# Transformer block: look-ahead masked attention, then gated FFN with spline-decoded weights

A Trainium2 kernel in raw Bass, and a series of changes to it. Each change is traced through the code, then its result is given.

The kernel runs 16 sequences of 256 tokens in eight turns of two, and every engine walks the same sorted list `STEPS`, taking the steps that name work for it. At the start it decodes the three FFN weight matrices from spline control points in the "ws" steps and splits weights into high and low parts. Each turn normalises `X`, projects queries and keys, takes row maxima in "s1", forms exponentials in "sc", and then runs the output projection and the gated FFN. Four single PSUM banks and two pairs of banks are handed from step to step by `places`, and the tensor engine waits on the semaphore of the step that last used a bank. SBUF buffers are reused between turns behind counting semaphores, and every transfer is issued from the sync queue.

## The inputs

The reference program's inputs, by name, type and shape:

~~~text
L0_attn_x: float32 [16, 256, 256]
L0_attn_wq: float32 [256, 256]
L0_attn_wk: float32 [256, 256]
L0_attn_wv: float32 [256, 256]
L0_attn_wo: float32 [256, 256]
L0_ffn_gate_cp: float32 [2033]
L0_ffn_up_cp: float32 [2033]
L0_ffn_down_cp: float32 [2033]
~~~

## The kernel

This version passes the check below.

~~~python
from contextlib import ExitStack
import numpy as np
import concourse.bass as bass
from concourse import mybir
F32 = mybir.dt.float32
F32R = mybir.dt.float32r
BF16 = mybir.dt.bfloat16
ALU = mybir.AluOpType
ACT = mybir.ActivationFunctionType
AX = mybir.AxisListType
B, S, D = 16, 256, 256
H, DH = 16, 16
INTER = 1024
WINDOW = 32
AHEAD = WINDOW // 2
EPS = 1e-5
SCALE = DH ** -0.5
NEG = -1e30
LOWEST = -3e38
SEQS = 2
T = SEQS * S
TURNS = B // SEQS
TT = T // 128
KB = D // 128
IB = INTER // 128
NP = H // 2
NG = H // 4
J1 = 128 - AHEAD
W1 = S - J1
W0 = 128 + AHEAD
SW = S + W1
STACK = 64
MROW = 3 * DH
DMA = 16
COMPRESSION = 128.9
NW = INTER * D
NC = max(16, int(NW / COMPRESSION))
NQ = NW // 128
TAPS, POWERS = 5, 4
CHUNKS = 3 * NQ // 512
def spline_grid():
    step = (NC - 1.0) / (NW - 1.0)
    first = np.clip(np.floor(np.arange(NQ) * 128 * step).astype(np.int64), 0, NC - 2)
    psi = np.arange(NQ) * 128 * step - first - 1.0
    return step, first, psi
STEP, FIRST, PSI = spline_grid()
COLUMNS = (np.arange(NQ).reshape(INTER, KB).T.reshape(-1), np.arange(NQ).reshape(D, IB).T.reshape(-1))
COLUMNS = (COLUMNS[0], COLUMNS[0], COLUMNS[1])
def spline_tables():
    p = np.arange(128) * STEP
    smooth = 0.5 * np.array([[0, 0, 2, 0, 0], [0, -1, 0, 1, 0], [-1, 4, -5, 2, 0], [-1, 3, -3, 1, 0]], np.float64)
    jump = 0.5 * np.array([[1, -2, 0, 2, -1], [1, -4, 6, -4, 1]], np.float64)
    binomial = ((1, 0, 0, 0), (1, 1, 0, 0), (1, 2, 1, 0), (1, 3, 3, 1))
    rows = np.zeros((3, 32, 2, 128), np.float64)
    for r in range(TAPS):
        for j in range(POWERS):
            for part, table in ((0, jump), (1, smooth)):
                for k in range(j, len(table)):
                    rows[:, r * POWERS + j, part] += table[k, r] * binomial[k][j] * p ** (k - j)
    rows[2] *= 0.5
    powers = np.zeros((3, 32, NQ), np.float64)
    for m in range(3):
        for j in range(POWERS):
            powers[m, j:TAPS * POWERS:POWERS] = PSI[COLUMNS[m]] ** j
    over = np.maximum(PSI[None, :] + p[:, None], 0.0) ** 2
    return (rows.reshape(96, -1).astype(np.float32), powers.reshape(96, -1).astype(np.float32),
            over.astype(np.float32))
PERIOD = 62.0
def steps_of_turn():
    out = [("x", 0, -59), ("la", 0, -55), ("la", 1, -53.5), ("lb", 0, -53), ("lb", 1, -52),
           ("zt", 0, -50), ("zt", 1, -48.5), ("ld", 0, -31), ("mt", 0, -5.5), ("ld", 1, -2.5), ("v", 0, 2),
           ("v", 1, 3.5), ("xr", 0, 8), ("xr", 1, 20), ("mt", 1, 25.5)]
    out += [("qk", i, -45 + 3 * i) for i in range(4)]
    for s in range(SEQS):
        out += [("s1", s * NP + p, 31 * s - 26 + 2.6 * p) for p in range(NP)]
        out += [("sc", s * NP + p, 31 * s + 3.9 * p) for p in range(NP)]
        out += [("ot", 2 * s, 31 * s + 34), ("ot", 2 * s + 1, 31 * s + 35.2), ("on", s, 31 * s + 38),
                ("wo", s, 31 * s + 41), ("ma", s, 31 * s + 43.5), ("mb", s, 31 * s + 45.5)]
    out += [("av", g, 7.8 * g + 8.1) for g in range(2 * NG)]
    out += [("z2", 0, 77.5), ("z2", 1, 80)]
    out += [("ga", ib, 83 + 3.7 * ib) for ib in range(IB)]
    out += [("up", ib, 84.85 + 3.7 * ib) for ib in range(IB)]
    out += [("ic", ib, 86.4 + 3.7 * ib) for ib in range(IB)]
    out += [("dn", i, 116 + 2.9 * i) for i in range(2 * TT)]
    out += [("y", 0, 128.5), ("y", 1, 140)]
    return out
def all_steps():
    out = [(t * PERIOD + at, what, t, n) for t in range(TURNS) for what, n, at in steps_of_turn()]
    out += [(-70, "raw", 0, 0), (-51, "split", 0, 0), (-47, "tap", 0, 0)]
    out += [((-33, -30.5, -28)[u] if u < 3 else -27 + 6.5 * (u - 2), "ws", 0, u) for u in range(CHUNKS)]
    return [i[1:] for i in sorted(out, key=lambda i: i[0])]
STEPS = all_steps()
def count_steps():
    seen, out = {}, {}
    for what, t, n in STEPS:
        seen[what] = seen.get(what, 0) + 1
        out[what, t, n] = seen[what]
    return out
COUNT = count_steps()
def nth(what, t, n):
    return COUNT[what, t, n] if t >= 0 else 0
RING = ("zt", "qk", "v", "mt", "av", "ot", "on", "wo", "z2", "ga", "up", "dn")
PAIRS = ("s1", "sc", "ws")
def places(kinds, banks):
    at = {i: k for k, i in enumerate(STEPS)}
    free, had, bank, before = [-1] * banks, [None] * banks, {}, {}
    for k, (what, t, n) in enumerate(STEPS):
        if what in kinds and not (what == "dn" and n % 4):
            b = min(range(banks), key=lambda i: free[i])
            assert free[b] < k, (what, t, n)
            bank[what, t, n], before[what, t, n] = b, had[b]
            had[b] = what, t, n
            free[b] = at["y", t, n // 4] if what == "dn" else k
    return bank, before
RING_BANK, RING_BEFORE = places(RING, 4)
PAIR_BANK, PAIR_BEFORE = places(PAIRS, 2)
BEFORE = {**RING_BEFORE, **PAIR_BEFORE}
def build(nc, x, wqk, wv, wo, points, powers, rows, over, ident, masks, out):
    ctx = ExitStack()
    with ctx:
        def sb(name, shape, dt=F32):
            return ctx.enter_context(nc.sbuf_tensor(name, shape, dt))
        def sem(name):
            return ctx.enter_context(nc.semaphore(name))
        ID = sb("ID", [128, 128])
        MASK = sb("MASK", [128, W0 + S], BF16)
        WQKh = sb("WQKh", [128, KB, 2 * D], F32R)
        WQKl = sb("WQKl", [128, KB, 2 * D], F32R)
        WV = sb("WV", [128, KB, 2 * D], F32R)
        WO = sb("WO", [128, KB, 2 * D], F32R)
        WGUh = sb("WGUh", [128, 2, KB, INTER], F32R)
        WGUl = sb("WGUl", [128, 2, KB, INTER], F32R)
        WD = sb("WD", [128, IB, 2 * D], F32R)
        X = sb("X", [128, TT, D])
        X1 = [sb(f"X1{i}", [128, TT, D]) for i in range(2)]
        Z = sb("Z", [128, TT, D])
        ST, MV, VE, RSTD = ([sb(f"{n}{i}", [128, TT] + w) for i in range(2)]
                            for n, w in (("ST", [6]), ("MV", [2]), ("VE", []), ("RSTD", [])))
        HALF = sb("HALF", [128, SEQS])
        ZT = sb("ZT", [128, 2, KB, T], F32R)
        YT = sb("YT", [128, 2, KB, T], F32R)
        OTT = sb("OTT", [128, 2, KB, S], F32R)
        QM = sb("QM", [128, SEQS, NP, S], F32R)
        KS = sb("KS", [128, SEQS, NP, S], F32R)
        QKS = [sb(f"QKS{i}", [128, 2, T], F32R) for i in range(3)]
        V = sb("V", [128, TT, H, 2, DH])
        M = sb("M", [128, SEQS, 2, H])
        P = sb("P", [128, 2, 4, SW])
        OT = sb("OT", [128, NG, S])
        R = sb("R", [128, TT, H])
        MT = sb("MT", [H, S], F32R)
        STAGED = [q[:, :, :] for q in QKS] + [
            X[:, :, :].rearrange("p j d -> p (j d)").rearrange("p (a t) -> p a t", a=2).bitcast(F32R)]
        RAW = P[:, :, :, :].rearrange("p a b c -> p (a b c)")
        with ExitStack() as early:
            TAP = early.enter_context(nc.sbuf_tensor("TAP", [96, NQ], F32))
            POWER = early.enter_context(nc.sbuf_tensor("POWER", [96, NQ], F32))
            OVER = early.enter_context(nc.sbuf_tensor("OVER", [128, NQ], F32))
            W = early.enter_context(nc.sbuf_tensor("W", [128, 4, 512], F32))
            ROWS = early.enter_context(nc.sbuf_tensor("ROWS", [96, 2, 128], F32))
        IN = sb("IN", [128, IB, 2, T], F32R)
        GU = sb("GU", [128, 2, T])
        ring = [ctx.enter_context(nc.psum_tensor(f"ring{i}", [128, 512], F32)) for i in range(4)]
        pairs = [ctx.enter_context(nc.psum_tensor(f"pair{i}", [128, 2, 512], F32)) for i in range(2)]
        const_loaded, raw_loaded, points_loaded, x_loaded = map(sem, (
            "const_loaded", "raw_loaded", "points_loaded", "x_loaded"))
        qk_loaded, m_loaded = ([sem(f"{n}{s}") for s in range(SEQS)] for n in ("qk_loaded", "m_loaded"))
        xr_loaded, y_stored = ([[sem(f"{n}{i}{s}") for s in range(SEQS)] for i in range(2)]
                               for n in ("xr_loaded", "y_stored"))
        filled, raw_high, raw_low, tapped, ws_over, ws_sum, ws_high, ws_low = map(sem, (
            "filled", "raw_high", "raw_low", "tapped", "ws_over", "ws_sum", "ws_high", "ws_low"))
        zt_made, qk_made, v_made, s1_made, mt_made, sc_made, av_made, ot_made, on_made, wo_made, z2_made = map(sem, (
            "zt_made", "qk_made", "v_made", "s1_made", "mt_made", "sc_made", "av_made", "ot_made", "on_made",
            "wo_made", "z2_made"))
        ga_made, up_made, dn_made, ws_made = map(sem, ("ga_made", "up_made", "dn_made", "ws_made"))
        zt_high, qk_high, v_done, exp_done, av_done, on_high, z2_high, tanh_done, in_high = map(sem, (
            "zt_high", "qk_high", "v_done", "exp_done", "av_done", "on_high", "z2_high", "tanh_done", "in_high"))
        zt_low, qk_low, max_done, mt_done, recip_done, ot_done, on_low, wo_done, z2_low, ga_done, up_done, y_done = map(
            sem, ("zt_low", "qk_low", "max_done", "mt_done", "recip_done", "ot_done", "on_low", "wo_done", "z2_low",
                  "ga_done", "up_done", "y_done"))
        stats_done, mean_done, var_done, rstd_done, norm_done = ([sem(f"{n}{i}") for i in range(2)] for n in (
            "stats_done", "mean_done", "var_done", "rstd_done", "norm_done"))
        sel_done, in_low = map(sem, ("sel_done", "in_low"))
        N_QK, N_M = 12 * DMA, 2 * DMA
        def emptied(step):
            what, t, n = step
            if what == "dn":
                return y_done, nth("y", t, n // 4)
            done = {"zt": zt_low, "qk": qk_low, "v": v_done, "mt": mt_done, "av": av_done, "ot": ot_done, "on": on_low,
                    "wo": wo_done, "z2": z2_low, "ga": ga_done, "up": up_done, "s1": max_done, "sc": exp_done,
                    "ws": ws_sum}[what]
            return done, nth(*step)
        def bank(what, t, n):
            return ring[RING_BANK[what, t, n - n % 4 if what == "dn" else n]]
        def pair(what, t, n):
            return pairs[PAIR_BANK[what, t, n]]
        def halves(bk):
            return bk[:].rearrange("p (k t) -> p k t", k=2)
        def seq(buf, part, s):
            return buf[:, part, :, s * S:(s + 1) * S]
        def raw(i, n):
            return RAW[:, i * KB * D:(i + n) * KB * D].rearrange("p (k c) -> p k c", k=KB)
        def spline_part(u, part):
            m, j = divmod(u, 4)
            if m < 2:
                return (WGUh, WGUl)[part][:, m, j // 2, j % 2 * 512:(j % 2 + 1) * 512]
            return WD[:, 2 * j:2 * j + 2, part * D:(part + 1) * D]
        def spline_over(u):
            m, j = divmod(u, 4)
            if m < 2:
                return OVER[:].rearrange("p (o k) -> p k o", k=KB)[:, j // 2, j % 2 * 512:(j % 2 + 1) * 512]
            return OVER[:].rearrange("p (h i) -> p i h", i=IB)[:, 2 * j:2 * j + 2, :]
        def shaped(ap, u):
            return ap if u < 8 else ap.rearrange("p (a n) -> p a n", a=2)
        block = ctx.enter_context(nc.Block())
        @block.sync
        def _(sp):
            def tokens(dram, t, s, n):
                a = t * T + s * S
                return dram[a:a + n, :].rearrange("(j p) d -> p j d", p=128)
            for what, t, n in STEPS:
                if what == "raw":
                    sp.dma_start(X[:], tokens(x, 0, 0, T)).then_inc(x_loaded, DMA)
                    sp.dma_start(ID[:], ident).then_inc(const_loaded, DMA)
                    sp.dma_start(raw(0, 2), wqk.rearrange("(k p) c -> p k c", p=128)).then_inc(raw_loaded, DMA)
                    sp.dma_start(raw(2, 1), wv.rearrange("(k p) c -> p k c", p=128)).then_inc(raw_loaded, DMA)
                    sp.dma_start(raw(3, 1), wo.rearrange("(k p) c -> p k c", p=128)).then_inc(raw_loaded, DMA)
                    sp.dma_start(MASK[:], masks).then_inc(const_loaded, DMA)
                    for dst, src in ((TAP, points), (POWER, powers), (OVER, over)):
                        sp.dma_start(dst[:], src).then_inc(points_loaded, DMA)
                    sp.dma_start(ROWS[:], rows.rearrange("r (a p) -> r a p", a=2)).then_inc(points_loaded, DMA)
                elif what == "x" and t:
                    if t:
                        sp.wait_ge(zt_made, nth("zt", t - 1, 1))
                    if t:
                        sp.wait_ge(qk_loaded[0], N_QK * t)
                    if t:
                        sp.wait_ge(qk_loaded[1], N_QK * t)
                    sp.dma_start(X[:], tokens(x, t, 0, T)).then_inc(x_loaded, DMA)
                elif what == "ld":
                    sp.wait_ge(filled, 4)
                    if t:
                        sp.wait_ge(sc_made, nth("sc", t - 1, n * NP + NP - 1))
                    sp.wait_ge(qk_low, nth("qk", t, 3))
                    for i in range(4):
                        w, a = divmod(i, 2)
                        hi, lo = (STAGED[i][:, part, n * S:(n + 1) * S].bitcast(F32) for part in range(2))
                        dst, parts = ((QM, (hi, lo, hi)), (KS, (hi, hi, lo)))[w]
                        for k, src in enumerate(parts):
                            r = STACK * a + DH * k
                            sp.dma_start(dst[r:r + DH, n, :, :].bitcast(F32), src).then_inc(qk_loaded[n], DMA)
                elif what == "mt":
                    sp.wait_ge(mt_done, nth("mt", t, n))
                    for a in range(2):
                        r = STACK * a + MROW
                        sp.dma_start(QM[r:r + 1, n, :, :].bitcast(F32),
                                     MT[a * NP:(a + 1) * NP, :].bitcast(F32)).then_inc(m_loaded[n], DMA)
                elif what == "xr":
                    if t >= 2:
                        sp.wait_ge(y_stored[t % 2][n], DMA * (t // 2))
                    sp.dma_start(X1[t % 2][:, 2 * n:2 * n + 2, :], tokens(x, t, n, S)).then_inc(xr_loaded[t % 2][n], DMA)
                elif what == "y":
                    sp.wait_ge(y_done, nth("y", t, n))
                    sp.dma_start(tokens(out, t, n, S), X1[t % 2][:, 2 * n:2 * n + 2, :]).then_inc(y_stored[t % 2][n], DMA)
            for i in range(2):
                for s in range(SEQS):
                    sp.wait_ge(y_stored[i][s], DMA * TURNS // 2)
        @block.gpsimd
        def _(pool):
            nc.gpsimd.memset(HALF[:], -0.5).then_inc(filled, 1)
            pool.wait_ge(filled, 1)
            nc.gpsimd.memset(KS[32:64, :, :, :].bitcast(F32), -1.0).then_inc(filled, 1)
            pool.wait_ge(filled, 2)
            nc.gpsimd.memset(KS[96:128, :, :, :].bitcast(F32), -1.0).then_inc(filled, 1)
            pool.wait_ge(filled, 3)
            nc.gpsimd.memset(V[:, :, :, 1, :], 1.0).then_inc(filled, 1)
            pool.wait_ge(filled, 4)
            for what, t, n in STEPS:
                if what in ("la", "ma"):
                    i = 0 if what == "la" else 1
                    j = slice(2 * n, 2 * n + 2)
                    pool.wait_ge(var_done[i], nth(what, t, n))
                    nc.gpsimd.tensor_tensor(RSTD[i][:, j], VE[i][:, j], HALF[:], ALU.pow).then_inc(rstd_done[i], 1)
                elif what == "ws":
                    pool.wait_ge(ws_high, n + 1)
                    nc.gpsimd.tensor_tensor(spline_part(n, 1), shaped(W[:, n % 4, :], n), spline_part(n, 0).bitcast(F32),
                                            ALU.subtract).then_inc(ws_low, 1)
                elif what == "sc" and n % 2:
                    k = n // 2 % 2
                    pool.wait_ge(exp_done, nth("sc", t, n))
                    nc.gpsimd.affine_select(out=P[:, k, :, 0:J1], in_=P[:, k, :, 0:J1], pattern=[[0, 4], [1, J1]],
                                            compare_op=ALU.is_ge, fill=0.0, base=AHEAD,
                                            channel_multiplier=-1).then_inc(sel_done, 1)
                    nc.gpsimd.affine_select(out=P[:, k, :, S:S + 128], in_=P[:, k, :, S:S + 128],
                                            pattern=[[0, 4], [1, 128]], compare_op=ALU.is_ge, fill=0.0,
                                            base=J1 + AHEAD - 128, channel_multiplier=-1).then_inc(sel_done, 1)
                elif what == "ic":
                    pool.wait_ge(in_high, nth("ic", t, n))
                    nc.gpsimd.tensor_tensor(IN[:, n, 1, :], GU[:, n % 2, :], IN[:, n, 0, :].bitcast(F32),
                                            ALU.subtract).then_inc(in_low, 1)
        @block.scalar
        def _(act):
            copy = lambda dst, src: nc.scalar.activation(dst, src, ACT.Copy)
            for what, t, n in STEPS:
                if what == "split":
                    act.wait_ge(raw_loaded, 3 * DMA)
                    copy(WQKh[:], raw(0, 2)).then_inc(raw_high, 1)
                    copy(WV[:, :, 0:D], raw(2, 1)).then_inc(raw_high, 1)
                    copy(WO[:, :, 0:D], raw(3, 1)).then_inc(raw_high, 1)
                elif what == "ws":
                    act.wait_ge(ws_sum, n + 1)
                    copy(spline_part(n, 0), shaped(W[:, n % 4, :], n)).then_inc(ws_high, 1)
                elif what == "zt":
                    act.wait_ge(zt_made, nth("zt", t, n))
                    if t:
                        act.wait_ge(v_made, nth("v", t - 1, 1))
                    copy(seq(ZT, 0, n), halves(bank(what, t, n))).then_inc(zt_high, 1)
                elif what == "qk":
                    act.wait_ge(qk_made, nth("qk", t, n))
                    if t:
                        act.wait_ge(qk_loaded[0], N_QK * t)
                    if t:
                        act.wait_ge(qk_loaded[1], N_QK * t)
                    copy(STAGED[n][:, 0, :], bank(what, t, n)[:]).then_inc(qk_high, 1)
                elif what == "v":
                    act.wait_ge(filled, 4)
                    act.wait_ge(v_made, nth("v", t, n))
                    if t:
                        act.wait_ge(av_made, nth("av", t - 1, 2 * NG - 1))
                    for j in range(2):
                        i = copy(V[:, 2 * n + j, :, 0, :],
                                 bank(what, t, n)[:, j * D:(j + 1) * D].rearrange("p (h c) -> p h c", c=DH))
                    i.then_inc(v_done, 1)
                elif what == "sc":
                    g = n // 2
                    act.wait_ge(sc_made, nth("sc", t, n))
                    if n % 2 == 0 and (g >= 2 or t):
                        act.wait_ge(av_made, nth("av", t, g - 2) if g >= 2 else nth("av", t - 1, 2 * NG - 2 + g))
                    if t == 0 and n == 0:
                        act.wait_ge(raw_low, 3)
                    nc.scalar.activation(P[:, g % 2, 2 * (n % 2):2 * (n % 2) + 2, :], pair(what, t, n)[:, :, 0:SW],
                                         ACT.Exp, scale=SCALE).then_inc(exp_done, 1)
                elif what == "av":
                    act.wait_ge(av_made, nth("av", t, n))
                    if n == 0:
                        if t:
                            act.wait_ge(ot_made, nth("ot", t - 1, 3))
                    elif n == NG:
                        act.wait_ge(ot_made, nth("ot", t, 1))
                    copy(OT[:, n % NG, :], bank(what, t, n)[:, 0:S]).then_inc(av_done, 1)
                elif what == "on":
                    act.wait_ge(on_made, nth("on", t, n))
                    if t + n:
                        act.wait_ge(wo_made, nth("wo", t, 0) if n else nth("wo", t - 1, 1))
                    copy(OTT[:, 0, :, :], halves(bank(what, t, n))).then_inc(on_high, 1)
                elif what == "z2":
                    act.wait_ge(z2_made, nth("z2", t, n))
                    if t:
                        act.wait_ge(up_made, nth("up", t - 1, IB - 1))
                    copy(seq(YT, 0, n), halves(bank(what, t, n))).then_inc(z2_high, 1)
                elif what == "ga":
                    act.wait_ge(ga_made, nth("ga", t, n))
                    if t or n >= 2:
                        act.wait_ge(in_low, nth("ic", t, n - 2) if n >= 2 else nth("ic", t - 1, IB - 2 + n))
                    nc.scalar.activation(GU[:, n % 2, :], bank(what, t, n)[:], ACT.Tanh, scale=0.5).then_inc(tanh_done, 1)
                elif what == "ic":
                    act.wait_ge(up_done, nth("up", t, n))
                    if t:
                        act.wait_ge(dn_made, nth("dn", t - 1, 2 * TT - 1))
                    copy(IN[:, n, 0, :], GU[:, n % 2, :]).then_inc(in_high, 1)
        @block.vector
        def _(dve):
            tt = nc.vector.tensor_tensor
            ts = nc.vector.tensor_scalar
            stt = nc.vector.scalar_tensor_tensor
            def low(dst, src, high):
                return tt(dst, src, high.bitcast(F32), ALU.subtract)
            for what, t, n in STEPS:
                if what == "split":
                    dve.wait_ge(raw_high, 3)
                    low(WQKl[:], raw(0, 2), WQKh[:]).then_inc(raw_low, 1)
                    low(WV[:, :, D:2 * D], raw(2, 1), WV[:, :, 0:D]).then_inc(raw_low, 1)
                    low(WO[:, :, D:2 * D], raw(3, 1), WO[:, :, 0:D]).then_inc(raw_low, 1)
                elif what == "tap":
                    dve.wait_ge(points_loaded, 4 * DMA)
                    tt(TAP[:], TAP[:], POWER[:], ALU.mult).then_inc(tapped, 1)
                elif what == "ws":
                    dve.wait_ge(ws_made, n + 1)
                    if n >= 4:
                        dve.wait_ge(ws_low, n - 3)
                    w, pr = shaped(W[:, n % 4, :], n), pair(what, t, n)
                    tt(w, shaped(pr[:, 0, :], n), spline_over(n), ALU.mult).then_inc(ws_over, 1)
                    dve.wait_ge(ws_over, n + 1)
                    tt(w, w, shaped(pr[:, 1, :], n), ALU.add).then_inc(ws_sum, 1)
                elif what in ("la", "ma"):
                    i, src = (0, X) if what == "la" else (1, X1[t % 2])
                    if what == "la":
                        dve.wait_ge(x_loaded, DMA * (t + 1))
                    else:
                        dve.wait_ge(wo_done, nth("wo", t, n))
                    js = (2 * n, 2 * n + 1)
                    for j in js:
                        last = nc.vector.bn_stats(ST[i][:, j, :], src[:, j, :])
                    last.then_inc(stats_done[i], 1)
                    dve.wait_ge(stats_done[i], nth(what, t, n))
                    for j in js:
                        last = nc.vector.bn_aggr(MV[i][:, j, :], ST[i][:, j, :])
                    last.then_inc(mean_done[i], 1)
                    dve.wait_ge(mean_done[i], nth(what, t, n))
                    ts(VE[i][:, js[0]:js[0] + 2], MV[i][:, js[0]:js[0] + 2, 1], EPS, None, ALU.add).then_inc(var_done[i], 1)
                elif what in ("lb", "mb"):
                    i, src, dst = (0, X, X) if what == "lb" else (1, X1[t % 2], Z)
                    dve.wait_ge(rstd_done[i], nth({"lb": "la", "mb": "ma"}[what], t, n))
                    for j in (2 * n, 2 * n + 1):
                        last = ts(dst[:, j, :], src[:, j, :], MV[i][:, j, 0:1], RSTD[i][:, j:j + 1], ALU.subtract, ALU.mult)
                    last.then_inc(norm_done[i], 1)
                elif what == "zt":
                    dve.wait_ge(zt_high, nth("zt", t, n))
                    low(seq(ZT, 1, n), halves(bank(what, t, n)), seq(ZT, 0, n)).then_inc(zt_low, 1)
                elif what == "qk":
                    dve.wait_ge(qk_high, nth("qk", t, n))
                    low(STAGED[n][:, 1, :], bank(what, t, n)[:], STAGED[n][:, 0, :]).then_inc(qk_low, 1)
                elif what == "s1":
                    s, p = divmod(n, NP)
                    dve.wait_ge(s1_made, nth("s1", t, n))
                    if p == 0:
                        if t:
                            dve.wait_ge(mt_made, nth("mt", t - 1, s))
                    if n == 0 and t == 0:
                        dve.wait_ge(const_loaded, 2 * DMA)
                    for it, c, w in ((0, 0, W0), (1, W0, S)):
                        for a in range(2):
                            scores = pair(what, t, n)[:, a, c:c + w]
                            i = nc.vector.tensor_tensor_reduce(
                                out=scores, in0=scores, in1=MASK[:, c:c + w], scale=1.0,
                                scalar=LOWEST, op0=ALU.add, op1=ALU.max, accum_out=M[:, s, it, a * NP + p:a * NP + p + 1])
                    i.then_inc(max_done, 1)
                elif what == "mt":
                    dve.wait_ge(mt_made, nth("mt", t, n))
                    if t + n:
                        dve.wait_ge(m_loaded[1 - n], N_M * (t + n))
                    nc.vector.tensor_copy(MT[:], bank(what, t, n)[0:H, 0:S]).then_inc(mt_done, 1)
                elif what == "ot":
                    dve.wait_ge(ot_made, nth("ot", t, n))
                    if t:
                        dve.wait_ge(z2_made, nth("z2", t - 1, n // 2))
                    heads = bank(what, t, n)[:].rearrange("p (h c) -> p h c", c=2 * DH)
                    nc.vector.reciprocal(R[:, n, :], heads[:, :, DH]).then_inc(recip_done, 1)
                    dve.wait_ge(recip_done, nth("ot", t, n))
                    tt(Z[:, n, :].rearrange("p (h c) -> p h c", c=DH), heads[:, :, 0:DH],
                       R[:, n, :].unsqueeze(2).broadcast_to([128, H, DH]), ALU.mult).then_inc(ot_done, 1)
                elif what == "on":
                    dve.wait_ge(on_high, nth("on", t, n))
                    low(OTT[:, 1, :, :], halves(bank(what, t, n)), OTT[:, 0, :, :]).then_inc(on_low, 1)
                elif what == "wo":
                    dve.wait_ge(xr_loaded[t % 2][n], DMA * (t // 2 + 1))
                    dve.wait_ge(wo_made, nth("wo", t, n))
                    x1 = X1[t % 2][:, 2 * n:2 * n + 2, :]
                    tt(x1, x1, halves(bank(what, t, n)), ALU.add).then_inc(wo_done, 1)
                elif what == "z2":
                    dve.wait_ge(z2_high, nth("z2", t, n))
                    low(seq(YT, 1, n), halves(bank(what, t, n)), seq(YT, 0, n)).then_inc(z2_low, 1)
                elif what == "ga":
                    gu = GU[:, n % 2, :]
                    dve.wait_ge(tanh_done, nth("ga", t, n))
                    stt(out=gu, in0=gu, scalar=1.0, in1=bank(what, t, n)[:], op0=ALU.add, op1=ALU.mult).then_inc(ga_done, 1)
                elif what == "up":
                    gu = GU[:, n % 2, :]
                    dve.wait_ge(up_made, nth("up", t, n))
                    dve.wait_ge(ga_done, nth("ga", t, n))
                    tt(gu, gu, bank(what, t, n)[:], ALU.mult).then_inc(up_done, 1)
                elif what == "y":
                    dve.wait_ge(dn_made, nth("dn", t, 4 * n + 3))
                    x1 = X1[t % 2][:, 2 * n:2 * n + 2, :]
                    tt(x1, x1, halves(bank("dn", t, 4 * n)), ALU.add).then_inc(y_done, 1)
        @block.tensor
        def _(pe):
            mm = nc.tensor.matmul
            turn_to = nc.tensor.transpose
            def turn_rows(bk, src, s, done):
                for k in range(KB):
                    for it in range(2):
                        i = turn_to(bk[:, k * S + it * 128:k * S + (it + 1) * 128],
                                    src[:, 2 * s + it, k * 128:(k + 1) * 128], ID[:])
                i.then_inc(done, 1)
            def columns(b, wh, wl, act, done):
                for kb in range(KB):
                    mm(b[:], wh[:, kb], act[:, 0, kb, :], start=kb == 0, stop=False)
                    mm(b[:], wh[:, kb], act[:, 1, kb, :], start=False, stop=False)
                    i = mm(b[:], wl[:, kb], act[:, 0, kb, :], start=False, stop=kb == KB - 1)
                i.then_inc(done, 1)
            def rows_of(b, first, blocks, act, w):
                for k in blocks:
                    mm(b, act(k, 0), w[:, k, 0:D], start=first and k == 0, stop=False, skip_group_check=True)
                    mm(b, act(k, 0), w[:, k, D:2 * D], start=False, stop=False, skip_group_check=True)
                    i = mm(b, act(k, 1), w[:, k, 0:D], start=False, stop=False, skip_group_check=True)
                return i
            for what, t, n in STEPS:
                if BEFORE.get((what, t, n)):
                    pe.wait_ge(*emptied(BEFORE[what, t, n]))
                if what in RING:
                    bk = bank(what, t, n)
                if what == "raw":
                    pe.wait_ge(const_loaded, 2 * DMA)
                elif what == "ws":
                    pe.wait_ge(tapped, 1)
                    m, j = divmod(n, 4)
                    for part in range(2):
                        i = mm(pair(what, t, n)[:, part, :], ROWS[32 * m:32 * m + 32, part, :],
                               TAP[32 * m:32 * m + 32, j * 512:(j + 1) * 512], start=True, stop=True)
                    i.then_inc(ws_made, 1)
                elif what == "zt":
                    pe.wait_ge(norm_done[0], nth("lb", t, n))
                    turn_rows(bk, X, n, zt_made)
                elif what == "qk":
                    pe.wait_ge(raw_low, 3)
                    pe.wait_ge(zt_low, nth("zt", t, 1))
                    cols = slice(n * 128, (n + 1) * 128)
                    columns(bk, WQKh[:, :, cols], WQKl[:, :, cols], ZT, qk_made)
                elif what == "v":
                    pe.wait_ge(zt_low, nth("zt", t, 1))
                    for j in range(2):
                        i = rows_of(bk[:, j * D:(j + 1) * D], j == 0, range(KB),
                                    lambda k, part: ZT[:, part, k, (2 * n + j) * 128:(2 * n + j + 1) * 128], WV)
                    i.then_inc(v_made, 1)
                elif what == "s1":
                    s, p = divmod(n, NP)
                    if p == 0:
                        pe.wait_ge(qk_loaded[s], N_QK * (t + 1))
                    pr = pair(what, t, n)
                    for it, c, w in ((0, 0, W0), (1, W0, S)):
                        for a in range(2):
                            r = slice(STACK * a, STACK * a + MROW)
                            i = mm(pr[:, a, c:c + w], QM[r, s, p, it * 128:(it + 1) * 128], KS[r, s, p, 0:w],
                                   start=it == 0, stop=it == 1, skip_group_check=True)
                    i.then_inc(s1_made, 1)
                elif what == "mt":
                    pe.wait_ge(max_done, nth("s1", t, n * NP + NP - 1))
                    for it in range(2):
                        i = turn_to(bk[0:H, it * 128:(it + 1) * 128], M[:, n, it, :], ID[:])
                    i.then_inc(mt_made, 1)
                elif what == "sc":
                    s, p = divmod(n, NP)
                    if p == 0:
                        pe.wait_ge(m_loaded[s], N_M * (t + 1))
                    pr = pair(what, t, n)
                    for jt, c, w in ((0, 0, S), (1, S, W1)):
                        for a in range(2):
                            r = slice(STACK * a, STACK * a + MROW + 1)
                            i = mm(pr[:, a, c:c + w], KS[r, s, p, jt * 128:(jt + 1) * 128], QM[r, s, p, S - w:S],
                                   start=jt == 0, stop=jt == 1, skip_group_check=True)
                    i.then_inc(sc_made, 1)
                elif what == "av":
                    pe.wait_ge(v_done, nth("v", t, 1))
                    pe.wait_ge(sel_done, nth("sc", t, 2 * n + 1) // 2 * 2)
                    for jt, c, w in ((0, 0, S), (1, S, W1)):
                        for hl in range(4):
                            i = mm(bk[32 * hl:32 * hl + 32, S - w:S],
                                   V[:, n // NG * 2 + jt, n % NG * 4 + hl, :, :].rearrange("p a c -> p (a c)"),
                                   P[:, n % 2, hl, c:c + w], start=jt == 0, stop=jt == 1)
                    i.then_inc(av_made, 1)
                elif what == "ot":
                    pe.wait_ge(av_done, nth("av", t, n // 2 * NG + NG - 1))
                    for g in range(NG):
                        i = turn_to(bk[:, g * 128:(g + 1) * 128], OT[:, g, n % 2 * 128:(n % 2 + 1) * 128], ID[:])
                    i.then_inc(ot_made, 1)
                elif what == "on":
                    pe.wait_ge(ot_done, nth("ot", t, 2 * n + 1))
                    turn_rows(bk, Z, n, on_made)
                elif what == "wo":
                    pe.wait_ge(on_low, nth("on", t, n))
                    for j in range(2):
                        i = rows_of(bk[:, j * D:(j + 1) * D], j == 0, range(KB),
                                    lambda k, part: OTT[:, part, k, j * 128:(j + 1) * 128], WO)
                    i.then_inc(wo_made, 1)
                elif what == "z2":
                    pe.wait_ge(norm_done[1], nth("mb", t, n))
                    turn_rows(bk, Z, n, z2_made)
                elif what in ("ga", "up"):
                    pe.wait_ge(ws_low, 8)
                    pe.wait_ge(z2_low, nth("z2", t, 1))
                    inner = slice(n * 128, (n + 1) * 128)
                    m = ("ga", "up").index(what)
                    columns(bk, WGUh[:, m, :, inner], WGUl[:, m, :, inner], YT, (ga_made, up_made)[m])
                elif what == "dn":
                    pe.wait_ge(ws_low, CHUNKS)
                    pe.wait_ge(in_low, nth("ic", t, IB - 1))
                    j, part = divmod(n, 2)
                    i = rows_of(bk[:, j % 2 * D:(j % 2 + 1) * D], j % 2 == 0,
                                range(part * IB // 2, (part + 1) * IB // 2),
                                lambda k, hl: IN[:, k, hl, j * 128:(j + 1) * 128], WD)
                    i.then_inc(dn_made, 1)
def kernel(L0_attn_x, L0_attn_wq, L0_attn_wk, L0_attn_wv, L0_attn_wo, L0_ffn_gate_cp, L0_ffn_up_cp,
           L0_ffn_down_cp):
    import ml_dtypes
    import concourse.bacc as bacc
    from concourse.bass_utils import run_bass_kernel_spmd
    def windows(cp, columns):
        cp = np.asarray(cp)
        at = np.clip(FIRST[columns][None, :] + np.arange(-1, TAPS - 1)[:, None], 0, NC - 1)
        rows = np.zeros((32, NQ), np.float32)
        rows[:TAPS * POWERS] = np.repeat(cp[at], POWERS, axis=0)
        return rows
    def by_head(w):
        return np.asarray(w).reshape(NP, 2, DH, D).transpose(3, 1, 2, 0).reshape(D, D)
    rows, powers, over = spline_tables()
    upper = np.triu(np.ones((128, 128)), 1) * NEG
    arrays = {
        "x": np.asarray(L0_attn_x).reshape(B * S, D),
        "wqk": np.concatenate([by_head(L0_attn_wq), by_head(L0_attn_wk)], axis=1),
        "wv": np.asarray(L0_attn_wv).T,
        "wo": np.asarray(L0_attn_wo).T,
        "points": np.concatenate([windows(c, q) for c, q in zip((L0_ffn_gate_cp, L0_ffn_up_cp, L0_ffn_down_cp), COLUMNS)]),
        "powers": powers,
        "rows": rows,
        "over": over,
        "ident": np.eye(128, dtype=np.float32),
        "masks": np.concatenate([np.zeros((128, AHEAD)), upper, np.zeros((128, 128 + AHEAD)), upper[:, :J1]],
                                axis=1).astype(ml_dtypes.bfloat16),
    }
    arrays = {k: np.ascontiguousarray(v) for k, v in arrays.items()}
    nc = bacc.Bacc("TRN2", target_bir_lowering=False, num_devices=1)
    args = [nc.dram_tensor(k, v.shape, mybir.dt.from_np(v.dtype), kind="ExternalInput").ap()
            for k, v in arrays.items()]
    out = nc.dram_tensor("out", (B * S, D), F32, kind="ExternalOutput").ap()
    build(nc, *args, out)
    r = run_bass_kernel_spmd(nc, [arrays], core_ids=[0])
    return r.results[0]["out"].reshape(B, S, D)
~~~

## The check

Each version is built for the chip and then run in the instruction-level simulator with its race detector on. The run must end, and the outputs must be finite and agree with the reference within bounds. A version can fail by a data race (a PSUM bank conflict among them), a semaphore race, a deadlock, NaN or inf, wrong values, a read of memory that it has not written, or a refusal by the build. The simulator fills memory that was never written with NaN and refuses most reads of bytes that still belong to an earlier tile.

## Change 1, to the kernel above

This one passes the check and is taken as given; a later change starts from it.

~~~diff
--- before.py
+++ after.py
@@ -269,9 +269,9 @@
         def _(pool):
             nc.gpsimd.memset(HALF[:], -0.5).then_inc(filled, 1)
             pool.wait_ge(filled, 1)
-            nc.gpsimd.memset(KS[32:64, :, :, :].bitcast(F32), -1.0).then_inc(filled, 1)
+            nc.gpsimd.memset(KS[32:64, :, :, :].bitcast(F32), 1.0).then_inc(filled, 1)
             pool.wait_ge(filled, 2)
-            nc.gpsimd.memset(KS[96:128, :, :, :].bitcast(F32), -1.0).then_inc(filled, 1)
+            nc.gpsimd.memset(KS[96:128, :, :, :].bitcast(F32), 1.0).then_inc(filled, 1)
             pool.wait_ge(filled, 3)
             nc.gpsimd.memset(V[:, :, :, 1, :], 1.0).then_inc(filled, 1)
             pool.wait_ge(filled, 4)
@@ -426,14 +426,9 @@
                     if p == 0:
                         if t:
                             dve.wait_ge(mt_made, nth("mt", t - 1, s))
-                    if n == 0 and t == 0:
-                        dve.wait_ge(const_loaded, 2 * DMA)
-                    for it, c, w in ((0, 0, W0), (1, W0, S)):
-                        for a in range(2):
-                            scores = pair(what, t, n)[:, a, c:c + w]
-                            i = nc.vector.tensor_tensor_reduce(
-                                out=scores, in0=scores, in1=MASK[:, c:c + w], scale=1.0,
-                                scalar=LOWEST, op0=ALU.add, op1=ALU.max, accum_out=M[:, s, it, a * NP + p:a * NP + p + 1])
+                    for it, cols in ((0, slice(0, W0)), (1, slice(W0, W0 + S))):
+                        i = nc.vector.tensor_reduce(out=M[:, s, it, :].rearrange("p (a k) -> p a k", a=2)[:, :, p],
+                                                    in_=pair(what, t, n)[:, :, cols], axis=AX.X, op=ALU.max, negate=True)
                     i.then_inc(max_done, 1)
                 elif what == "mt":
                     dve.wait_ge(mt_made, nth("mt", t, n))
~~~

## Change 2, on top of change 1

This one passes the check and is taken as given; some later changes start from it.

~~~diff
--- before.py
+++ after.py
@@ -16,7 +16,6 @@
 EPS = 1e-5
 SCALE = DH ** -0.5
 NEG = -1e30
-LOWEST = -3e38
 SEQS = 2
 T = SEQS * S
 TURNS = B // SEQS
@@ -115,7 +114,7 @@
 RING_BANK, RING_BEFORE = places(RING, 4)
 PAIR_BANK, PAIR_BEFORE = places(PAIRS, 2)
 BEFORE = {**RING_BEFORE, **PAIR_BEFORE}
-def build(nc, x, wqk, wv, wo, points, powers, rows, over, ident, masks, out):
+def build(nc, x, wqk, wv, wo, points, powers, rows, over, ident, identb, upper, out):
     ctx = ExitStack()
     with ctx:
         def sb(name, shape, dt=F32):
@@ -123,7 +122,8 @@
         def sem(name):
             return ctx.enter_context(nc.semaphore(name))
         ID = sb("ID", [128, 128])
-        MASK = sb("MASK", [128, W0 + S], BF16)
+        IDB = sb("IDB", [128, 128], BF16)
+        UP = sb("UP", [128, 256], BF16)
         WQKh = sb("WQKh", [128, KB, 2 * D], F32R)
         WQKl = sb("WQKl", [128, KB, 2 * D], F32R)
         WV = sb("WV", [128, KB, 2 * D], F32R)
@@ -225,7 +225,8 @@
                     sp.dma_start(raw(0, 2), wqk.rearrange("(k p) c -> p k c", p=128)).then_inc(raw_loaded, DMA)
                     sp.dma_start(raw(2, 1), wv.rearrange("(k p) c -> p k c", p=128)).then_inc(raw_loaded, DMA)
                     sp.dma_start(raw(3, 1), wo.rearrange("(k p) c -> p k c", p=128)).then_inc(raw_loaded, DMA)
-                    sp.dma_start(MASK[:], masks).then_inc(const_loaded, DMA)
+                    for dst, src in ((IDB, identb), (UP, upper)):
+                        sp.dma_start(dst[:], src).then_inc(const_loaded, DMA)
                     for dst, src in ((TAP, points), (POWER, powers), (OVER, over)):
                         sp.dma_start(dst[:], src).then_inc(points_loaded, DMA)
                     sp.dma_start(ROWS[:], rows.rearrange("r (a p) -> r a p", a=2)).then_inc(points_loaded, DMA)
@@ -496,7 +497,7 @@
                 if what in RING:
                     bk = bank(what, t, n)
                 if what == "raw":
-                    pe.wait_ge(const_loaded, 2 * DMA)
+                    pe.wait_ge(const_loaded, 3 * DMA)
                 elif what == "ws":
                     pe.wait_ge(tapped, 1)
                     m, j = divmod(n, 4)
@@ -610,8 +611,8 @@
         "rows": rows,
         "over": over,
         "ident": np.eye(128, dtype=np.float32),
-        "masks": np.concatenate([np.zeros((128, AHEAD)), upper, np.zeros((128, 128 + AHEAD)), upper[:, :J1]],
-                                axis=1).astype(ml_dtypes.bfloat16),
+        "identb": np.eye(128, dtype=ml_dtypes.bfloat16),
+        "upper": np.concatenate([upper, np.zeros((128, AHEAD)), upper[:, :J1]], axis=1).astype(ml_dtypes.bfloat16),
     }
     arrays = {k: np.ascontiguousarray(v) for k, v in arrays.items()}
     nc = bacc.Bacc("TRN2", target_bir_lowering=False, num_devices=1)
~~~

## Change 3, on top of change 2

~~~diff
--- before.py
+++ after.py
@@ -100,20 +100,11 @@
     return COUNT[what, t, n] if t >= 0 else 0
 RING = ("zt", "qk", "v", "mt", "av", "ot", "on", "wo", "z2", "ga", "up", "dn")
 PAIRS = ("s1", "sc", "ws")
-def places(kinds, banks):
-    at = {i: k for k, i in enumerate(STEPS)}
-    free, had, bank, before = [-1] * banks, [None] * banks, {}, {}
-    for k, (what, t, n) in enumerate(STEPS):
-        if what in kinds and not (what == "dn" and n % 4):
-            b = min(range(banks), key=lambda i: free[i])
-            assert free[b] < k, (what, t, n)
-            bank[what, t, n], before[what, t, n] = b, had[b]
-            had[b] = what, t, n
-            free[b] = at["y", t, n // 4] if what == "dn" else k
-    return bank, before
-RING_BANK, RING_BEFORE = places(RING, 4)
-PAIR_BANK, PAIR_BEFORE = places(PAIRS, 2)
-BEFORE = {**RING_BEFORE, **PAIR_BEFORE}
+def opens_bank(what, n):
+    return what in RING and not (what == "dn" and n % 4)
+RING_USES = [i for i in STEPS if opens_bank(i[0], i[2])]
+PAIR_USES = [i for i in STEPS if i[0] in PAIRS]
+PLACE = {i: k for uses in (RING_USES, PAIR_USES) for k, i in enumerate(uses)}
 def build(nc, x, wqk, wv, wo, points, powers, rows, over, ident, identb, upper, out):
     ctx = ExitStack()
     with ctx:
@@ -147,7 +138,7 @@
         M = sb("M", [128, SEQS, 2, H])
         P = sb("P", [128, 2, 4, SW])
         OT = sb("OT", [128, NG, S])
-        R = sb("R", [128, TT, H])
+        R = sb("R", [128, H])
         MT = sb("MT", [H, S], F32R)
         STAGED = [q[:, :, :] for q in QKS] + [
             X[:, :, :].rearrange("p j d -> p (j d)").rearrange("p (a t) -> p a t", a=2).bitcast(F32R)]
@@ -191,9 +182,9 @@
                     "ws": ws_sum}[what]
             return done, nth(*step)
         def bank(what, t, n):
-            return ring[RING_BANK[what, t, n - n % 4 if what == "dn" else n]]
+            return ring[PLACE[what, t, n - n % 4 if what == "dn" else n] % 4]
         def pair(what, t, n):
-            return pairs[PAIR_BANK[what, t, n]]
+            return pairs[PLACE[what, t, n] % 2]
         def halves(bk):
             return bk[:].rearrange("p (k t) -> p k t", k=2)
         def seq(buf, part, s):
@@ -441,10 +432,10 @@
                     if t:
                         dve.wait_ge(z2_made, nth("z2", t - 1, n // 2))
                     heads = bank(what, t, n)[:].rearrange("p (h c) -> p h c", c=2 * DH)
-                    nc.vector.reciprocal(R[:, n, :], heads[:, :, DH]).then_inc(recip_done, 1)
+                    nc.vector.reciprocal(R[:], heads[:, :, DH]).then_inc(recip_done, 1)
                     dve.wait_ge(recip_done, nth("ot", t, n))
                     tt(Z[:, n, :].rearrange("p (h c) -> p h c", c=DH), heads[:, :, 0:DH],
-                       R[:, n, :].unsqueeze(2).broadcast_to([128, H, DH]), ALU.mult).then_inc(ot_done, 1)
+                       R[:].unsqueeze(2).broadcast_to([128, H, DH]), ALU.mult).then_inc(ot_done, 1)
                 elif what == "on":
                     dve.wait_ge(on_high, nth("on", t, n))
                     low(OTT[:, 1, :, :], halves(bank(what, t, n)), OTT[:, 0, :, :]).then_inc(on_low, 1)
@@ -492,8 +483,10 @@
                     i = mm(b, act(k, 1), w[:, k, 0:D], start=False, stop=False, skip_group_check=True)
                 return i
             for what, t, n in STEPS:
-                if BEFORE.get((what, t, n)):
-                    pe.wait_ge(*emptied(BEFORE[what, t, n]))
+                if what in PAIRS and PLACE[what, t, n] >= 2:
+                    pe.wait_ge(*emptied(PAIR_USES[PLACE[what, t, n] - 2]))
+                elif opens_bank(what, n) and PLACE[what, t, n] >= 4:
+                    pe.wait_ge(*emptied(RING_USES[PLACE[what, t, n] - 4]))
                 if what in RING:
                     bk = bank(what, t, n)
                 if what == "raw":
@@ -527,8 +520,12 @@
                     for it, c, w in ((0, 0, W0), (1, W0, S)):
                         for a in range(2):
                             r = slice(STACK * a, STACK * a + MROW)
-                            i = mm(pr[:, a, c:c + w], QM[r, s, p, it * 128:(it + 1) * 128], KS[r, s, p, 0:w],
-                                   start=it == 0, stop=it == 1, skip_group_check=True)
+                            mm(pr[:, a, c:c + w], QM[r, s, p, it * 128:(it + 1) * 128], KS[r, s, p, 0:w],
+                               start=it == 0, stop=False, skip_group_check=True)
+                    for a in range(2):
+                        i = mm(pr[:, a, AHEAD:AHEAD + 384].rearrange("p (i j) -> p i j", j=128)[:, 0:3:2, :],
+                               IDB[:], UP[:].rearrange("p (i j) -> p i j", i=2), start=False, stop=True,
+                               skip_group_check=True)
                     i.then_inc(s1_made, 1)
                 elif what == "mt":
                     pe.wait_ge(max_done, nth("s1", t, n * NP + NP - 1))
~~~

The change assigns PSUM banks in rotation through `PLACE`, shrinks `R` to one slot, and adds the mask to the "s1" scores with a matmul of `IDB` and `UP`. Two things are to be checked: whether every wait for `y_done` before reusing a "dn" bank can be met by steps not queued behind it, and whether each write of `R` follows the previous "ot" multiply's read.

Ring use k waits for use k − 4. After "dn" 0 of turn 0 (at 116) come "av" 6 of turn 1 (116.9), "mt" 0 of turn 2 (118.5), "av" 7 of turn 1 (124.7) and "v" 0 of turn 2 (126). That "v" waits for `y_done` 1. On the vector queue "y" 0 of turn 0 (128.5) stands behind "ot" 2 of turn 1 (127), which waits for `ot_made` 7. The tensor engine's part of that "ot" is queued behind the waiting "v". The circle closes, and this is a deadlock in turn 2.

`R` now has one slot of `H` values, and turn 0 reaches it much earlier. "ot" 0 (34) multiplies by `R[:]`. "ot" 1 (35.2) issues `nc.vector.reciprocal(R[:], heads[:, :, DH])` as the next vector instruction.

With t = 0 its only wait is `ot_made` 2. The tensor engine raises that after `av_done` and the release of an "mt" bank, neither of which follows the multiply. The multiply raises `ot_done`, on which this reciprocal does not wait. The write of `R` is unordered against the earlier read: a data race, met before the deadlock.

Verdict: it fails with a data race.

Result: the version failed with a data race.

~~~text
RaceCondition: Single-core race (core 0)
WRITE(R) without proper synchronization with prior op READ(R) which is DVE instruction #104, but this WRITE is only synchronized with DVE instructions through #103.
Prior Instruction I-2250 : DVE TensorTensor wait:S[recip_done]>=1 out=[dt.float32@Z_set:[[1024, 128], [1, 256]]] in=[dt.float32@ring0_set:[[512, 128], [32, 16], [1, 16]], dt.float32@R_set:[[16, 128], [1, 16], [0, 16]]] op=AluOpType.mult  update:S[ot_done]++1
Current Instruction I-2252 : DVE Reciprocal wait:S[ot_made]>=2 out=[dt.float32@R_set:[[16, 128], [1, 16]]] in=[dt.float32@ring1_set+16:[[512, 128], [32, 16]]]  update:S[recip_done]++1
~~~

## Change 4, to the kernel above

~~~diff
--- before.py
+++ after.py
@@ -124,6 +124,7 @@
             return ctx.enter_context(nc.semaphore(name))
         ID = sb("ID", [128, 128])
         MASK = sb("MASK", [128, W0 + S], BF16)
+        MASKED = sb("MASKED", [128, S], BF16)
         WQKh = sb("WQKh", [128, KB, 2 * D], F32R)
         WQKl = sb("WQKl", [128, KB, 2 * D], F32R)
         WV = sb("WV", [128, KB, 2 * D], F32R)
@@ -430,9 +431,8 @@
                         dve.wait_ge(const_loaded, 2 * DMA)
                     for it, c, w in ((0, 0, W0), (1, W0, S)):
                         for a in range(2):
-                            scores = pair(what, t, n)[:, a, c:c + w]
                             i = nc.vector.tensor_tensor_reduce(
-                                out=scores, in0=scores, in1=MASK[:, c:c + w], scale=1.0,
+                                out=MASKED[:, 0:w], in0=pair(what, t, n)[:, a, c:c + w], in1=MASK[:, c:c + w], scale=1.0,
                                 scalar=LOWEST, op0=ALU.add, op1=ALU.max, accum_out=M[:, s, it, a * NP + p:a * NP + p + 1])
                     i.then_inc(max_done, 1)
                 elif what == "mt":
~~~

The change allocates `MASKED` in SBUF and directs the elementwise output of the "s1" `tensor_tensor_reduce` there in BF16, where it formerly went back to the scores in PSUM. Two things are to be checked: whether the SBUF tensors together still fit each partition with `MASKED` added, and whether the successive writes of `MASKED` by the vector engine are ordered without a semaphore wait between them.

`MASKED` is 256 BF16 elements, 512 bytes per partition. The other tensors allocated before the early group are 65,536 for the weights, 32,768 for `QM` and `KS`, 24,576 for `ZT`, `YT` and `V`, 16,384 for `X`, `X1` and `Z`, 12,800 for `P`, 12,288 for `QKS`, 8,192 for `OTT` and `OT`, 1,864 for the small buffers and 1,312 for `ID` and `MASK`. Together with `MASKED` they come to 176,232.

The early group, 33,792, fits and is released. `IN` takes 8 × 2 × 512 × 4 = 32,768 and raises the sum to 209,000. A partition has 224 KiB less 16 KiB of DMA scratch, 212,992 bytes, so at most 3,992 are left. `GU` asks for 2 × 512 × 4 = 4,096, which is at least 104 too many.

In "s1" four calls per step write `MASKED[:, 0:w]` from one vector queue with no wait between them. No line reads those bytes, and `M` is filled through `accum_out`, so the surviving value reaches no result. That question is not met, because allocating `GU` fails before any instruction exists.

Verdict: the build refuses it.

Result: the version was refused by the build.

~~~text
AssertionError: ran out of SBUF while allocating tensor GU (dt.float32[128, 2, 512]); need 4096B, have 3744B (base=225600, top=229344)
  line 626, in kernel: build(nc, *args, out)
  line 163, in build: GU = sb("GU", [128, 2, T])
  line 122, in sb: return ctx.enter_context(nc.sbuf_tensor(name, shape, dt))
~~~

## Change 5, on top of change 2

~~~diff
--- before.py
+++ after.py
@@ -527,8 +527,12 @@
                     for it, c, w in ((0, 0, W0), (1, W0, S)):
                         for a in range(2):
                             r = slice(STACK * a, STACK * a + MROW)
-                            i = mm(pr[:, a, c:c + w], QM[r, s, p, it * 128:(it + 1) * 128], KS[r, s, p, 0:w],
-                                   start=it == 0, stop=it == 1, skip_group_check=True)
+                            mm(pr[:, a, c:c + w], QM[r, s, p, it * 128:(it + 1) * 128], KS[r, s, p, 0:w],
+                               start=it == 0, stop=False, skip_group_check=True)
+                    for a in range(2):
+                        i = mm(pr[:, a, AHEAD:AHEAD + 384].rearrange("p (i j) -> p i j", j=128)[:, 0:3:2, :],
+                               IDB[:], UP[:].rearrange("p (i j) -> p i j", i=2), start=False, stop=True,
+                               skip_group_check=True)
                     i.then_inc(s1_made, 1)
                 elif what == "mt":
                     pe.wait_ge(max_done, nth("s1", t, n * NP + NP - 1))
~~~

The change adds the mask to the "s1" scores on the tensor engine, with one matmul of `IDB` and `UP` per half of the pair before the maximum is taken. Two things are to be checked: whether the strided output columns starting at `AHEAD` line up with the keys that `UP` masks for both query tiles, and whether the `start=False` matmuls add to finished scores in each bank.

The slice `AHEAD:AHEAD + 384` covers columns 16–399 in three blocks of 128, and `0:3:2` keeps 16–143 and 272–399. Query tile 0 fills columns 0–143 with keys 0–143, so the first block is keys 16–143. Tile 1 starts at column 144 with key 0, so the second block is keys 128–255. The first half of `UP` masks key 16 + c where c exceeds the row. The second half has 16 zero columns, then masks key 144 + c where c exceeds the row. Both say that query i keeps keys up to i + 16.

Each `a` of a pair is one 2 KiB bank. The `it` 0 matmul has `start=True`, which clears the bank's written-bits and sets those of columns 0–143. The `it` 1 matmul finds clear bits in 144–399, writes there and sets them. The mask matmul, `start=False`, therefore finds every bit of its columns set and adds `UP`, since `IDB` is the identity.

Matmuls complete in program order, so `s1_made` on the last one covers all six. `IDB` and `UP` have landed behind `3 * DMA`. The reduction takes the maximum of kept keys, and "sc" subtracts it.

Verdict: it passes the check.

Result: the version passed the check.

## Change 6, on top of change 2

~~~diff
--- before.py
+++ after.py
@@ -100,20 +100,11 @@
     return COUNT[what, t, n] if t >= 0 else 0
 RING = ("zt", "qk", "v", "mt", "av", "ot", "on", "wo", "z2", "ga", "up", "dn")
 PAIRS = ("s1", "sc", "ws")
-def places(kinds, banks):
-    at = {i: k for k, i in enumerate(STEPS)}
-    free, had, bank, before = [-1] * banks, [None] * banks, {}, {}
-    for k, (what, t, n) in enumerate(STEPS):
-        if what in kinds and not (what == "dn" and n % 4):
-            b = min(range(banks), key=lambda i: free[i])
-            assert free[b] < k, (what, t, n)
-            bank[what, t, n], before[what, t, n] = b, had[b]
-            had[b] = what, t, n
-            free[b] = at["y", t, n // 4] if what == "dn" else k
-    return bank, before
-RING_BANK, RING_BEFORE = places(RING, 4)
-PAIR_BANK, PAIR_BEFORE = places(PAIRS, 2)
-BEFORE = {**RING_BEFORE, **PAIR_BEFORE}
+def opens_bank(what, n):
+    return what in RING and not (what == "dn" and n % 4)
+RING_USES = [i for i in STEPS if opens_bank(i[0], i[2])]
+PAIR_USES = [i for i in STEPS if i[0] in PAIRS]
+PLACE = {i: k for uses in (RING_USES, PAIR_USES) for k, i in enumerate(uses)}
 def build(nc, x, wqk, wv, wo, points, powers, rows, over, ident, identb, upper, out):
     ctx = ExitStack()
     with ctx:
@@ -147,7 +138,7 @@
         M = sb("M", [128, SEQS, 2, H])
         P = sb("P", [128, 2, 4, SW])
         OT = sb("OT", [128, NG, S])
-        R = sb("R", [128, TT, H])
+        R = sb("R", [128, H])
         MT = sb("MT", [H, S], F32R)
         STAGED = [q[:, :, :] for q in QKS] + [
             X[:, :, :].rearrange("p j d -> p (j d)").rearrange("p (a t) -> p a t", a=2).bitcast(F32R)]
@@ -191,9 +182,9 @@
                     "ws": ws_sum}[what]
             return done, nth(*step)
         def bank(what, t, n):
-            return ring[RING_BANK[what, t, n - n % 4 if what == "dn" else n]]
+            return ring[PLACE[what, t, n - n % 4 if what == "dn" else n] % 4]
         def pair(what, t, n):
-            return pairs[PAIR_BANK[what, t, n]]
+            return pairs[PLACE[what, t, n] % 2]
         def halves(bk):
             return bk[:].rearrange("p (k t) -> p k t", k=2)
         def seq(buf, part, s):
@@ -269,17 +260,14 @@
         @block.gpsimd
         def _(pool):
             nc.gpsimd.memset(HALF[:], -0.5).then_inc(filled, 1)
-            pool.wait_ge(filled, 1)
             nc.gpsimd.memset(KS[32:64, :, :, :].bitcast(F32), 1.0).then_inc(filled, 1)
-            pool.wait_ge(filled, 2)
             nc.gpsimd.memset(KS[96:128, :, :, :].bitcast(F32), 1.0).then_inc(filled, 1)
-            pool.wait_ge(filled, 3)
             nc.gpsimd.memset(V[:, :, :, 1, :], 1.0).then_inc(filled, 1)
-            pool.wait_ge(filled, 4)
             for what, t, n in STEPS:
                 if what in ("la", "ma"):
                     i = 0 if what == "la" else 1
                     j = slice(2 * n, 2 * n + 2)
+                    pool.wait_ge(filled, 1)
                     pool.wait_ge(var_done[i], nth(what, t, n))
                     nc.gpsimd.tensor_tensor(RSTD[i][:, j], VE[i][:, j], HALF[:], ALU.pow).then_inc(rstd_done[i], 1)
                 elif what == "ws":
@@ -441,10 +429,10 @@
                     if t:
                         dve.wait_ge(z2_made, nth("z2", t - 1, n // 2))
                     heads = bank(what, t, n)[:].rearrange("p (h c) -> p h c", c=2 * DH)
-                    nc.vector.reciprocal(R[:, n, :], heads[:, :, DH]).then_inc(recip_done, 1)
+                    nc.vector.reciprocal(R[:], heads[:, :, DH]).then_inc(recip_done, 1)
                     dve.wait_ge(recip_done, nth("ot", t, n))
                     tt(Z[:, n, :].rearrange("p (h c) -> p h c", c=DH), heads[:, :, 0:DH],
-                       R[:, n, :].unsqueeze(2).broadcast_to([128, H, DH]), ALU.mult).then_inc(ot_done, 1)
+                       R[:].unsqueeze(2).broadcast_to([128, H, DH]), ALU.mult).then_inc(ot_done, 1)
                 elif what == "on":
                     dve.wait_ge(on_high, nth("on", t, n))
                     low(OTT[:, 1, :, :], halves(bank(what, t, n)), OTT[:, 0, :, :]).then_inc(on_low, 1)
@@ -492,8 +480,10 @@
                     i = mm(b, act(k, 1), w[:, k, 0:D], start=False, stop=False, skip_group_check=True)
                 return i
             for what, t, n in STEPS:
-                if BEFORE.get((what, t, n)):
-                    pe.wait_ge(*emptied(BEFORE[what, t, n]))
+                if what in PAIRS and PLACE[what, t, n] >= 2:
+                    pe.wait_ge(*emptied(PAIR_USES[PLACE[what, t, n] - 2]))
+                elif opens_bank(what, n) and PLACE[what, t, n] >= 4:
+                    pe.wait_ge(*emptied(RING_USES[PLACE[what, t, n] - 4]))
                 if what in RING:
                     bk = bank(what, t, n)
                 if what == "raw":
@@ -527,8 +517,12 @@
                     for it, c, w in ((0, 0, W0), (1, W0, S)):
                         for a in range(2):
                             r = slice(STACK * a, STACK * a + MROW)
-                            i = mm(pr[:, a, c:c + w], QM[r, s, p, it * 128:(it + 1) * 128], KS[r, s, p, 0:w],
-                                   start=it == 0, stop=it == 1, skip_group_check=True)
+                            mm(pr[:, a, c:c + w], QM[r, s, p, it * 128:(it + 1) * 128], KS[r, s, p, 0:w],
+                               start=it == 0, stop=False, skip_group_check=True)
+                    for a in range(2):
+                        i = mm(pr[:, a, AHEAD:AHEAD + 384].rearrange("p (i j) -> p i j", j=128)[:, 0:3:2, :],
+                               IDB[:], UP[:].rearrange("p (i j) -> p i j", i=2), start=False, stop=True,
+                               skip_group_check=True)
                     i.then_inc(s1_made, 1)
                 elif what == "mt":
                     pe.wait_ge(max_done, nth("s1", t, n * NP + NP - 1))
~~~

The change rotates PSUM banks through `PLACE`, shrinks `R`, adds the mask by matmul in "s1", and replaces the waits between GPSIMD memsets with a `filled` wait in "la" and "ma". Two things are to be checked: whether `filled` at 1 proves `HALF` written before `ALU.pow` reads it, and whether each `y_done` wait for a "dn" bank precedes no step that `y_done` needs.

The `HALF` memset is the first of four that raise `filled`. Each Q7 core takes Pool instructions in order, and an instruction completes only when all eight cores have answered, so the count of 1 is `HALF`'s and `ALU.pow` is covered.

Ring use k waits for use k − 4, so "v" 0 of turn 2 (126) waits for the `y_done` of "dn" 0 of turn 0 (116). That "y" (128.5) is behind "ot" 2 of turn 1 (127) on the vector queue, whose transposes are behind the "v": a deadlock. The single slot of `R` is also rewritten by "ot" 1 with no wait for the "ot" 0 multiply. Both come long after Pool's opening instructions.

Those break first. In the `HALF` memset core 2 writes partitions 32–47. The `KS[32:64, :, :, :]` memset starts at partition 32 and, with cores counted from the start partition, its first 16 partitions go to core 0, whose reach includes 32–47. The Trainium skill's page "GPSIMD Engine Reference" says that consecutive Pool instructions are no barrier between cores. With the wait between them gone, core 0 can start while core 2 is still writing there, and two cores write the same partitions unordered.

Verdict: it fails with a data race.

Result: the version failed with a data race.

~~~text
RaceCondition: Serialization hazard (Pool instruction with Q7 core 2 writing SBUF partitions 32-47 then Pool instruction with Q7 core 0 writing SBUF partitions 32-47): the earlier instruction is Pool instruction #5 and engine Pool is only synchronized with Pool instructions through #4 when the current instruction issues; two Q7 cores both reading, or both writing, the same 16 SBUF partitions at the same time can corrupt data and hang the Pool engine (seen on trn2 hardware). Make the Pool engine wait for the earlier instruction's completion before it issues the current one.
Earlier instruction:
I-443 :  PL Memset out=[dt.float32@HALF_set:[[2, 128], [1, 2]]] mode=Const constant=3204448256  update:S[filled]++1
Current instruction:
[cut]
~~~
